# A change to a kernel

A Trainium2 kernel in raw Bass. Each change is traced through the code before it is run; then its result is given, and at the end why.

## The kernel

This version passes the check below. Parts that the changes do not touch are left out, as marked.

~~~python
import concourse.bass as bass
from concourse import mybir
from contextlib import ExitStack
def decoder_kernel(nc: bass.Bass, w, out):
    fp32 = mybir.dt.float32
    bf16 = mybir.dt.bfloat16
    int32 = mybir.dt.int32
    uint8 = mybir.dt.uint8
    ALU = mybir.AluOpType
    ACT = mybir.ActivationFunctionType
    AX = mybir.AxisListType
    B, S, D = w["x"].shape
    DC = w["ctx_768"].shape[2]
    P = 128
    NT = B * S // P
    N = B * S
    HALF = N // 2
    EPS = 1e-5
    CH, HD = 16, 8
# ... lines 20 to 27 stand in the diff
    XATTN1_SCALE = DH1 ** -0.5
    NHP = H1 // 2
    E0 = 8
# ... lines 31 to 33 left out
    NS = 32
    BQ = P // NS
    ROUNDS = 6
# ... lines 37 to 39 left out
    HT = NT // 2
    HB = B // 2
    ctx = ExitStack()
    with ctx:
        def sb(name, shape, dt=fp32):
            return ctx.enter_context(nc.sbuf_tensor(name, shape, dt))
        def sem(name):
            return ctx.enter_context(nc.semaphore(name))
# ... lines 48 to 51 left out
        bank = [ctx.enter_context(nc.psum_tensor(f"bank{i}", [P, 512], fp32)) for i in range(8)]
        X = sb("X", [P, NT, D])
        XN = sb("XN", [P, NT, D])
        XT = sb("XT", [P, N])
# ... lines 56 to 59 left out
        CTXT = sb("CTXT", [DC, N])
        ident = sb("ident", [P, P])
        perm = sb("perm", [P, P], bf16)
        causal = sb("causal", [P, NPAIR, S], bf16)
        onesb = sb("onesb", [P, P], bf16)
        trib = sb("trib", [P, P], bf16)
        em8 = sb("em8", [P, NT, E0])
        jconst = sb("jconst", [P, NC, E1], int32)
# ... lines 68 to 74 stand in the diff
        bv0 = sb("bv0", [P, D])
        W1a = sb("W1a", [P, E0 + 1, D])
# ... lines 77 to 79 left out
        Bn = sb("Bn", [NS, D])
        Cn = sb("Cn", [P, BQ, NS])
        BT = sb("BT", [P, NS])
        CT = sb("CT", [P, BQ, D])
        Apow = sb("Apow", [P, ROUNDS, 2, P])
# ... lines 85 to 88 left out
        Wk1 = sb("Wk1", [DC, H1 * DH1])
# ... lines 90 to 120 stand in the diff
        rO = sb("rO", [P, B, NPAIR])
        K0T = sb("K0T", [P, N])
# ... lines 123 to 144 left out
        add = sb("add", [P, E1], int32)
        eqb = sb("eqb", [P, NT, E1], bf16)
        ST = sb("ST", [P, 2, 2, S])
# ... lines 148 to 155 stand in the diff
        ld_x = pair_of("ld_x")
        ld_ctx = sem("ld_ctx")
        ld_vecs = sem("ld_vecs")
        ld_qkv = sem("ld_qkv")
        ld_x0 = sem("ld_x0")
        ld_bv = sem("ld_bv")
        ld_mask = sem("ld_mask")
        ld_ssm = sem("ld_ssm")
# ... lines 164 to 168 left out
        c_ident = sem("c_ident")
# ... lines 170 to 176 stand in the diff
        xt_psum = pair_of("xt_psum")
        xt_ready = pair_of("xt_ready")
        prep_psum = sem("prep_psum")
        prep_act = sem("prep_act")
        v0_psum = sem("v0_psum")
        v0_ready = sem("v0_ready")
        mask_ready = sem("mask_ready")
        kv_psum = sem("kv_psum")
# ... lines 185 to 202 stand in the diff
        a_scores = sem("a_scores")
# ... lines 204 to 208 left out
        a_norm = sem("a_norm")
        o_psum = pair_of("o_psum")
        o_act = pair_of("o_act")
        o_dve = pair_of("o_dve")
# ... lines 213 to 235 left out
        f_h = sem("f_h")
# ... lines 237 to 242 left out
        s_gelu = pair_of("s_gelu")
# ... lines 244 to 271 left out
        def half(h):
            return slice(h * HALF, (h + 1) * HALF)
# ... lines 274 to 280 stand in the diff
            def tokens(ap):
                return ap.rearrange("b s d -> (b s) d").rearrange("(t p) d -> p t d", p=P)
            for h in range(2):
                sp.dma_start(X[:, tiles(h), :], tokens(w["x"])[:, tiles(h), :]).then_inc(ld_x[h], 16)
            sp.dma_start(Wqkv[:, :], w["L0_attn_qkv_kernel"]).then_inc(ld_qkv, 16)
            sp.dma_start(vecs[0:3, :].rearrange("s (c e) -> s c e", e=HD),
                         w["L0_attn_qkv_bias"].rearrange("o (c s e) -> (o s) c e", s=3, e=HD)).then_inc(ld_vecs, 16)
            for row, name in ((3, "L0_xattn_bq"), (4, "L0_xattn_bk"), (13, "L0_ffn_sb1"), (22, "L0_ffn_sb3")):
                sp.dma_start(vecs[row:row + 1, :], w[name].unsqueeze(0)).then_inc(ld_vecs, 16)
            for row, name in ((5, "L0_ffn_b1"), (14, "L0_ffn_b3"), (23, "L0_ffn_gate_w")):
                sp.dma_start(vecs[row:row + 8, :], w[name]).then_inc(ld_vecs, 16)
            sp.dma_start(CTX[:, :, :], tokens(w["ctx_768"])).then_inc(ld_ctx, 16)
# ... lines 293 to 320 stand in the diff
                sp.dma_start(o_d[h, :, :].rearrange("(c e) (b s) -> e b c s", e=HD, s=S)
                             .rearrange("e b c s -> (e b) c s"), OT2).then_inc(st_o[h], 16)
# ... lines 323 to 331 stand in the diff
                                     ).then_inc(ld_f1, 16)
            for t in range(NT):
                sp.wait_ge(m_done, t + 1)
                sp.dma_start(out.rearrange("b s d -> (b s) d")[t * P:(t + 1) * P, :], X[:, t, :]
                             ).then_inc(st_out, 16)
            sp.wait_ge(st_out, 16 * NT)
        @block.gpsimd
        def _(pool):
            nc.gpsimd.memset(ident[:, :], 0.0).then_inc(c_zero, 1)
            nc.gpsimd.memset(magic[:, :], 0x5f3759df).then_inc(c_magic, 1)
            pool.wait_ge(c_zero, 1)
# ... lines 343 to 362 stand in the diff
            nc.gpsimd.tensor_copy(perm[:, :].rearrange("k (g c t) -> k g c t", g=2, c=CH),
                                  ident[:, :].rearrange("k (g t c) -> k g c t", g=2, c=CH)).then_inc(c_misc, 1)
            for e in range(E0):
# ... lines 366 to 372 stand in the diff
                nc.gpsimd.affine_select(out=part, in_=part, compare_op=ALU.is_ge, fill=-1.0e38, base=0,
                                        pattern=[[0, NPAIR], [-1, S]], channel_multiplier=1).then_inc(c_misc, 1)
            pool.wait_ge(c_misc, 4 + E0 + 2)
            nc.gpsimd.affine_select(out=trib[:, :], in_=trib[:, :], compare_op=ALU.is_gt, fill=0.0, base=0,
                                    pattern=[[1, P]], channel_multiplier=-1).then_inc(c_misc, 1)
# ... lines 378 to 386 stand in the diff
                pool.dma_start(dst[:, E0, :], w[one]).then_inc(ld_f0, 16)
            pool.dma_start(b2a[0:E0, :], w["L0_ffn_b2"]).then_inc(ld_f0, 16)
            pool.dma_start(b2a[E0:E0 + 1, :], w["L0_ffn_sb2"].unsqueeze(0)).then_inc(ld_f0, 16)
# ... lines 390 to 393 left out
            for dst, name in ((gamma, "L1_attn_gamma"), (beta, "L1_attn_beta"), (bo, "L1_xattn_b_o")):
                pool.dma_start(dst[:, :], w[name].partition_broadcast(P)).then_inc(ld_rows, 16)
# ... lines 396 to 407 left out
            for t in range(NT):
                if t % HT == 0:
                    h = t // HT
                    pool.wait_ge(xn_ready[h], 5 * HT)
                    rows = X[:, h * HT:(h + 1) * HT, :]
# ... lines 413 to 416 left out
        C_MISC = 4 + E0 + 2 + 1 + 2
        @block.tensor
        def _(pe):
            mm = nc.tensor.matmul
            def transpose_xn(n, h, b):
                pe.wait_ge(xn_ready[h], HT * (n + 1))
# ... lines 423 to 426 left out
                for t in range(HT):
                    last = nc.tensor.transpose(bank[b][:, t * P:(t + 1) * P], XN[:, h * HT + t, :], ident[:, :])
                last.then_inc(xt_psum[h], 1)
# ... lines 430 to 446 stand in the diff
                for t in range(HT):
# ... lines 448 to 454 stand in the diff
            pe.wait_ge(ld_x0, 48)
# ... lines 456 to 480 stand in the diff
                    pe.wait_ge(pow_ready, 1)
                if n >= 3:
# ... lines 483 to 497 stand in the diff
                    last = nc.tensor.transpose(bank[3 + n % 2][:, p4 * P:(p4 + 1) * P],
                                               Es[:, n % 3, p4 * P:(p4 + 1) * P], ident[:, :])
                last.then_inc(a_tr, 1)
# ... lines 501 to 508 stand in the diff
                    first = (4 * n + p4) * 2 * VW
                    last = mm(bank[5][:, p4 * VN:(p4 + 1) * VN],
                              PTs[:, n % 2, p4 * P:(p4 + 1) * P], att[:, first:first + VN], start=True, stop=True)
                last.then_inc(a_pv, 1)
# ... lines 513 to 520 stand in the diff
                    if pair % 4 == 3:
# ... lines 522 to 529 stand in the diff
                if h == 0:
                    pe.wait_ge(o_act[0], 1)
# ... lines 532 to 554 left out
            def cross0_values(h):
                pe.wait_ge(b_trc[h], 1)
                pe.wait_ge(v0_ready, 2)
                for i in range(HB):
                    u, o, r, t = i // 4, (i // 2) % 2, i % 2, i // 2
                    first = h * HALF + 2 * P + u * P + o * S
# ... lines 561 to 576 left out
            def up0_first(h, e):
# ... lines 578 to 584 stand in the diff
                    pe.wait_ge(f_silu, i - 1)
                mm(bank[i % 2][:, :], W1a[:, e, :], XT[:, half(h)], start=True, stop=True).then_inc(f_h1, 1)
            def up0_third(h, e):
                i = (E0 + 1) * h + e
                if i >= 2:
                    pe.wait_ge(f_h, i - 1)
                mm(bank[2 + i % 2][:, :], W3a[:, e, :], XT[:, half(h)], start=True, stop=True).then_inc(f_h3, 1)
# ... lines 592 to 594 left out
            def down0(h, e):
# ... lines 596 to 602 left out
                for t in range(HT):
                    dst = bank[4 + i % 2][:, t * P:(t + 1) * P]
                    tt = h * HT + t
                    last = mm(dst, hid0[:, i % 2, t * P:(t + 1) * P], W2a[:, e, :], start=True, stop=not shared)
                    if shared:
                        last = mm(dst, combT[:, tt * P:(tt + 1) * P], b2a[:, :], start=False, stop=True)
                last.then_inc(f_out, 1)
# ... lines 610 to 624 stand in the diff
                    tile = HT * h + i
                    last = mm(bank[kv_bank(j)][:, :], CTXT[:, tile * P:(tile + 1) * P], Wv1[:, :], start=True, stop=True)
                last.then_inc(kv_psum, 1)
            def inject(h):
                pe.wait_ge(xt_ready[h], 4)
                for q in range(BQ):
                    first = h * HALF + q * 2 * S
# ... lines 632 to 634 left out
            def widen(h, r):
                k = 2 ** r
                pe.wait_ge(s_state[h], r + 1)
                dst = bank[7][:, 0:2 * S].rearrange("p (b s) -> p b s", s=S)[:, :, k:S]
                mm(dst, Apow[:, r, 1, :], ST[:, h, :, 0:S - k], start=False, stop=(r == ROUNDS - 1),
                   skip_group_check=True).then_inc(s_psum[h], 1)
# ... lines 641 to 646 left out
            def queries1(h, i):
# ... lines 648 to 652 left out
                mm(bank[4 + 2 * h + i % 2][:, :], Wq1[:, i * P:(i + 1) * P], XT[:, half(h)], start=True, stop=True
                   ).then_inc(c_q[h], 1)
# ... lines 655 to 661 stand in the diff
                bias = per_col(maskrow[0:1, t * P:(t + 1) * P], NHP)
                mm(dst[:, :], onesb[0:1, :], bias, start=True, stop=False, skip_group_check=True)
# ... lines 664 to 740 left out
            def prefix():
# ... lines 742 to 744 left out
                for t in range(NT - 1):
                    last = mm(bank[7][:, (t + 1) * E1:NT * E1], onesb[:, :], per_col(eqb[:, t, :], NT - 1 - t),
                              start=False, stop=(t == NT - 2), skip_group_check=True)
                last.then_inc(r_pre, 1)
# ... lines 749 to 773 stand in the diff
# ... lines 774 to 794 left out
            for e in range(E0 + 1):
# ... lines 796 to 817 left out
# ... lines 818 to 831 stand in the diff
                queries1(0, i)
# ... lines 833 to 843 stand in the diff
                    transpose_probs1(t - 1)
# ... lines 845 to 851 stand in the diff
# ... lines 852 to 873 left out
        def _(act):
            AF = nc.scalar.activation
# ... lines 876 to 899 stand in the diff
            act.wait_ge(prep_psum, 4)
            act.wait_ge(c_fill, 4)
            AF(BT[:, :], bank[2][:, 0:NS], ACT.Copy)
            for q in range(BQ):
                rows = slice(q * NS, (q + 1) * NS)
                AF(CT[rows, q, :], bank[2][rows, NS:NS + P], ACT.Copy)
            AF(Apow[:, 0, 1, :], bank[2][:, NS + P:NS + 2 * P], ACT.Copy).then_inc(pow_ready, 1)
# ... lines 907 to 921 stand in the diff
                AF(Es[:, n % 3, :], Es[:, n % 3, :], ACT.Exp, scale=ATTN_SCALE).then_inc(a_exp, 1)
            def copy_probs(n):
# ... lines 924 to 926 left out
                AF(PTs[:, n % 2, :], bank[3 + n % 2][:, :], ACT.Copy).then_inc(a_trc, 1)
# ... lines 928 to 958 left out
            def weigh0(h, e):
# ... lines 960 to 964 left out
                for t in range(HT):
                    tt = HT * h + t
                    last = AF(part0[:, i % 2, t, :], bank[4 + i % 2][:, t * P:(t + 1) * P], ACT.Copy,
                              scale=comb[:, tt, e:e + 1])
                last.then_inc(f_part, 1)
            def keys_values1(j):
                h, i = j // 8, (j % 8) // 2
                act.wait_ge(kv_psum, j + 1)
                dst = K1T[:, i, half(h)] if j % 2 == 0 else V1[:, HT * h + i, :]
                AF(dst, bank[kv_bank(j)][:, :], ACT.Copy).then_inc(kv_ready, 1)
# ... lines 975 to 996 left out
            def gelu(e, f, h):
# ... lines 998 to 1001 left out
                AF(hid[:, e % 2, f, half(h)], bank[i % 4][:, :], ACT.Gelu).then_inc(m_gelu, 1)
# ... lines 1003 to 1006 left out
# ... lines 1007 to 1026 stand in the diff
            for e in range(1, E0 + 1):
# ... lines 1028 to 1042 left out
            for e in range(E0 + 1):
# ... lines 1044 to 1048 left out
                weigh0((0, 1)[e > 0], (e - 1) % (E0 + 1))
# ... lines 1050 to 1072 stand in the diff
                    copy_probs1(t - 1)
# ... lines 1074 to 1095 left out
        def _(dve):
            V = nc.vector
            steps = [0]
            def then(ins):
                steps[0] += 1
                ins.then_inc(v_step, 1)
                dve.wait_ge(v_step, steps[0])
# ... lines 1103 to 1158 left out
            dve.wait_ge(c_magic, 1)
# ... lines 1160 to 1195 stand in the diff
                o = o.rearrange("p q (r v) -> p q r v", r=2)
                then(V.reciprocal(rO[:, n, :].rearrange("p (q r) -> p q r", r=2), o[:, :, :, 2 * HD]))
                inv = rO[:, n, :].rearrange("p (q r) -> p q r", r=2)
                for g2 in range(2):
                    rows = slice(g2 * S, (g2 + 1) * S)
# ... lines 1201 to 1213 left out
            def outputs_by_feature(h):
# ... lines 1215 to 1221 left out
                last.then_inc(o_dve[h], 1)
            def add_attention(h):
# ... lines 1224 to 1238 stand in the diff
                e = E0s[:, h * HALF:h * HALF + 2 * P].rearrange("p (a s) -> p a s", s=S)
                then(V.tensor_reduce(sm[:, NT + h, 0, 0:4], s, AX.X, ALU.max))
                V.tensor_tensor(e, s, per_row(sm[:, NT + h, 0, 0:4], S), ALU.subtract).then_inc(b_sub[h], 1)
# ... lines 1242 to 1394 left out
            for n in range(B + 4):
                if n >= 4:
# ... lines 1397 to 1417 stand in the diff
            ln_moments(1, 1)
# ... lines 1419 to 1549 left out
~~~

## The check

Each version is built for the chip and then run in the instruction-level simulator with its race detector on. The run must end, and the outputs must be finite and agree with the reference within bounds. A version can fail by a data race, a semaphore race, a deadlock, NaN or inf, wrong values, a read of memory that it has not written, or a refusal by the build. The simulator fills memory that was never written with NaN and refuses most reads of bytes that still belong to an earlier tile.

## Change 1, to the kernel above

~~~diff
--- before.py
+++ after.py
@@ -20,8 +20,7 @@
     GT = S // CH
     NPAIR = S // (2 * GT)
     VW = 2 * HD + 1
-    VN = 6 * VW
-    TERMS = 9
+    VN = 2 * VW
     ATTN_SCALE = 1.0 / (2.0 * D) ** 0.5
     XATTN0_SCALE = 1.0 / float(D) ** 0.5
     H1, DH1 = 8, 64
@@ -68,7 +67,6 @@
         magic = sb("magic", [P, HT], int32)
         vecs = sb("vecs", [31, P])
         cols = sb("cols", [P, 31])
-        Wp = sb("Wp", [P, 3, D])
         Wq0 = sb("Wq0", [P, D])
         Wk0 = sb("Wk0", [DC, D])
         Wv0 = sb("Wv0", [DC, D])
@@ -90,31 +88,35 @@
         Wv1 = sb("Wv1", [DC, H1 * DH1])
         Wo1 = sb("Wo1", [P, NHP, D])
         Wqkv = Wo1[:, 0:3, :].rearrange("p a d -> p (a d)")
+        Wp = Wqkv.rearrange("d (c s e) -> d s c e", s=3, e=HD)
         Wg = sb("Wg", [P, E1])
         Wb = sb("Wb", [P, 2 * E1 * F1 * P])
         W1b = Wb[:, 0:E1 * F1 * P].rearrange("p (e f) -> p e f", e=E1)
         W2b = Wb[:, E1 * F1 * P:].rearrange("p (e k d) -> p e k d", e=E1, d=D)
-        QS = Wb[:, 0:3 * N].bitcast(bf16).rearrange("p (s a n) -> p s a n", s=2, a=3)
+        KH = Wb[:, 0:N].rearrange("p (c n t) -> p n c t", c=CH, t=GT)
+        VH = Wb[:, N:2 * N].rearrange("p (c n t) -> p n c t", c=CH, t=GT)
+        QA = Wb[:, 2 * N:4 * N].rearrange("p (g n a) -> p g n a", g=2, a=S)
         masku = sb("masku", [P, N], uint8)
         maskf = sb("maskf", [P, N])
         maskrow = sb("maskrow", [1, N], bf16)
         CTXTM = maskf[0:DC, :]
         QKVT = sb("QKVT", [P, 3, N])
         big = sb("big", [P, 16 * N])
-        Q9 = big[0:TERMS * HD, 0:8 * N].bitcast(bf16).rearrange("p (h n) -> p h n", h=2)
-        K9 = big[0:TERMS * HD, 8 * N:].bitcast(bf16).rearrange("p (h n) -> p h n", h=2)
+        KB = big[:, 8 * N:].rearrange("p (a n k) -> p a n k", a=NPAIR, k=S)
         K1T = big[:, 0:4 * N].rearrange("p (a n) -> p a n", n=N)
         V1 = big[:, 4 * N:8 * N].rearrange("p (t n) -> p t n", t=NT)
         ys = big[:, 8 * N:].rearrange("p (e t d) -> p e t d", e=E1, d=D)
         V2 = sb("V2", [P, CH, S])
+        QH = V2[:, :, :].rearrange("p c s -> p (c s)").rearrange("p (c n t) -> p n c t", c=CH, t=GT)
         VB = B * NPAIR * VW
-        VP = VB + VN - 2 * VW
+        VP = VB
         att = sb("att", [P, VP + 2 * N])
         Vb = att[:, 0:VB].rearrange("p (b q r v) -> p b q r v", b=B, r=2, v=VW)
         Opos = att[:, VP:VP + N].rearrange("p (h a e b) -> p h a e b", h=2, a=NPAIR, e=HD)
-        V2r = att[:, VP + N:VP + 2 * N].rearrange("p (q g r c t) -> p q g r c t", g=2, r=2, t=GT, c=CH)
         OT2 = att[0:S, VP + N:VP + 2 * N].rearrange("p (c s) -> p c s", s=S)
         OT = sb("OT", [P, N])
+        pairs = sb("pairs", [P, NPAIR])
+        evens = sb("evens", [P, 2])
         mx0 = sb("mx0", [P, B, NPAIR])
         Es = sb("Es", [P, 3, 512])
         PTs = sb("PTs", [P, 2, 512])
@@ -148,8 +150,7 @@
         GA = QKVT[:, 2, :].rearrange("p (t d) -> p t d", d=D)
         GB = XN[:, :, :]
         nanm = QKVT[:, 1, :].bitcast(int32).rearrange("p (t d) -> p t d", d=D)
-        qk_d = nc.dram_tensor("qk_scratch", [2, 2, 3, HD, CH, HALF], bf16).ap()
-        v_d = nc.dram_tensor("v_scratch", [P, N], fp32).ap()
+        qkv_d = [nc.dram_tensor(f"{name}_scratch", [P, N], fp32).ap() for name in ("q", "k", "v")]
         o_d = nc.dram_tensor("o_scratch", [2, P, HALF], fp32).ap()
         def pair_of(name):
             return [sem(f"{name}_a"), sem(f"{name}_b")]
@@ -170,7 +171,7 @@
         c_magic = sem("c_magic")
         c_azero = sem("c_azero")
         c_fill = sem("c_fill")
-        c_wp = sem("c_wp")
+        c_heads = sem("c_heads")
         c_misc = sem("c_misc")
         v_step = sem("v_step")
         xn_ready = pair_of("xn_ready")
@@ -185,18 +186,20 @@
         kv_ready = sem("kv_ready")
         pow_psum = sem("pow_psum")
         pow_ready = sem("pow_ready")
-        qk_psum = sem("qk_psum")
-        qk_copied = sem("qk_copied")
-        qk_rest = sem("qk_rest")
-        qk_mid = sem("qk_mid")
-        qk_low = sem("qk_low")
-        v_psum = sem("v_psum")
+        p_psum = pair_of("p_psum")
+        k_copied = sem("k_copied")
+        q_copied = sem("q_copied")
         v_copied = sem("v_copied")
-        st_qk = [pair_of("st_q"), pair_of("st_k")]
-        ld_qk = pair_of("ld_qk")
+        st_k = sem("st_k")
+        st_q = sem("st_q")
         st_v = sem("st_v")
-        ld_v2 = sem("ld_v2")
-        v_order = sem("v_order")
+        ld_kh = sem("ld_kh")
+        ld_qh = sem("ld_qh")
+        ld_vh = sem("ld_vh")
+        kb_dve = sem("kb_dve")
+        kb_act = sem("kb_act")
+        kb_pool = sem("kb_pool")
+        qa_dve = sem("qa_dve")
         v2_psum = sem("v2_psum")
         vb_act = sem("vb_act")
         vb_dve = sem("vb_dve")
@@ -274,7 +277,7 @@
         def tiles(h):
             return slice(h * HT, (h + 1) * HT)
         def kv_bank(j):
-            return j % 4 if j < 13 else 6 + j % 2
+            return 2 + j % 4 if j < 8 else j % 4
         SEARCH = BITS // STEP
         @block.sync
         def _(sp):
@@ -293,28 +296,16 @@
             sp.dma_start(Wk0[:, :], w["L0_xattn_Wk"]).then_inc(ld_x0, 16)
             sp.dma_start(Wv0[:, :], w["L0_xattn_Wv"]).then_inc(ld_x0, 16)
             sp.dma_start(Wq0[:, :], w["L0_xattn_Wq"]).then_inc(ld_x0, 16)
-            for h in range(2):
-                for s in range(2):
-                    sp.wait_ge(qk_low, 2 * h + s + 1)
-                    for a in range(3):
-                        sp.dma_start(qk_d[s, h, a, :, :, :].rearrange("e c n -> c e n"),
-                                     QS[:, s, a, half(h)]).then_inc(st_qk[s][h], 16)
-                if h == 0:
-                    sp.wait_ge(v_copied, 2)
-                    sp.dma_start(v_d, QKVT[:, 2, :]).then_inc(st_v, 16)
-                for s in range(2):
-                    sp.wait_ge(st_qk[s][h], 48)
-                    parts = qk_d[s, h, :, :, :, :].rearrange("a e c n -> a e (c n)")
-                    for j in range(3):
-                        for first, last, at in (((0, 3, 0),) if s == 0 or j == 0 else ((j, 3, 0), (0, j, 3 - j))):
-                            rows = slice((3 * j + at) * HD, (3 * j + at + last - first) * HD)
-                            dst = (Q9, K9)[s][rows, h, :]
-                            sp.dma_start(dst, parts[first:last, :, :].rearrange("a e n -> (a e) n")
-                                         ).then_inc(ld_qk[h], 16)
-                    if h == 0 and s == 0:
-                        sp.wait_ge(st_v, 16)
-                        sp.dma_start(V2[:, :, :], v_d.rearrange("(c e) (b s) -> e b c s", e=HD, s=S)
-                                     .rearrange("e b c s -> (e b) c s")).then_inc(ld_v2, 16)
+            def by_head(s):
+                return qkv_d[s].rearrange("(c e) (h x) -> e h c x", e=HD, x=S).rearrange("e h c x -> (e h) c x")
+            for s, copied, stored in ((1, k_copied, st_k), (0, q_copied, st_q), (2, v_copied, st_v)):
+                sp.wait_ge(copied, 2)
+                sp.dma_start(qkv_d[s], QKVT[:, s, :]).then_inc(stored, 16)
+            for s, stored, dst, loaded in ((1, st_k, Wb[:, 0:N], ld_kh),
+                                           (0, st_q, V2[:, :, :].rearrange("p c s -> p (c s)"), ld_qh),
+                                           (2, st_v, Wb[:, N:2 * N], ld_vh)):
+                sp.wait_ge(stored, 16)
+                sp.dma_start(dst.rearrange("p (c x) -> p c x", x=S), by_head(s)).then_inc(loaded, 16)
             for h in range(2):
                 sp.wait_ge(o_act[h], 1)
                 sp.wait_ge(o_dve[h], 1)
@@ -323,9 +314,8 @@
                 sp.wait_ge(st_o[h], 16)
                 sp.dma_start(OT[:, half(h)], o_d[h, :, :]).then_inc(ld_o[h], 16)
                 if h == 0:
-                    for s in range(2):
-                        for part_h in range(2):
-                            sp.wait_ge(st_qk[s][part_h], 48)
+                    sp.wait_ge(a_scores, B)
+                    sp.wait_ge(v2_psum, 4)
                     sp.dma_start(W1b, w["L1_ffn_W1"].rearrange("e d f -> d e f")).then_inc(ld_f1, 16)
                     for e in range(E1):
                         sp.dma_start(W2b[:, e, :, :], w["L1_ffn_W2"][e, :, :].rearrange("(k p) d -> p k d", p=P)
@@ -343,20 +333,14 @@
             nc.gpsimd.affine_select(out=ident[:, :], in_=ident[:, :], compare_op=ALU.not_equal, fill=1.0, base=0,
                                     pattern=[[-1, P]], channel_multiplier=1).then_inc(c_ident, 1)
             nc.gpsimd.memset(Apow[:, 0, 0, :], 0.0).then_inc(c_azero, 1)
-            pool.wait_ge(ld_qkv, 16)
-            nc.gpsimd.tensor_copy(Wp[:, :, :].rearrange("d s (c e) -> d c s e", e=HD),
-                                  Wqkv[:, :].rearrange("d (c s e) -> d c s e", s=3, e=HD)).then_inc(c_wp, 1)
-            pool.wait_ge(c_azero, 1)
-            for q in range(BQ):
-                pool.dma_start(Apow[q * NS:(q + 1) * NS, 0, 0, q * NS:(q + 1) * NS], w["L1_attn_A"]
-                               ).then_inc(ld_ssm, 16)
-                pool.dma_start(Cn[:, q, :], w["L1_attn_C"]).then_inc(ld_ssm, 16)
-            pool.dma_start(Bn[:, :], w["L1_attn_B"]).then_inc(ld_ssm, 16)
-            pool.dma_start(bv0[:, :], w["L0_xattn_bv"].partition_broadcast(P)).then_inc(ld_bv, 16)
-            nc.gpsimd.memset(causal[:, :, :], 0.0).then_inc(c_fill, 1)
-            nc.gpsimd.memset(trib[:, :], 1.0).then_inc(c_fill, 1)
             nc.gpsimd.memset(att[:, 0:VP], 0.0).then_inc(c_fill, 1)
             nc.gpsimd.memset(CT[:, :, :], 0.0).then_inc(c_fill, 1)
+            nc.gpsimd.memset(causal[:, :, :], 0.0).then_inc(c_fill, 1)
+            pool.wait_ge(xn_ready[1], HT)
+            pool.dma_start(bv0[:, :], w["L0_xattn_bv"].partition_broadcast(P)).then_inc(ld_bv, 16)
+            pool.dma_start(masku[:, :], w["mask_BxS2_bk0"].rearrange("b s -> (b s)").partition_broadcast(P)
+                           ).then_inc(ld_mask, 16)
+            nc.gpsimd.memset(trib[:, :], 1.0).then_inc(c_fill, 1)
             nc.gpsimd.iota(jconst[:, :, :], pattern=[[1, NC], [0, E1]], base=1, channel_multiplier=0).then_inc(c_misc, 1)
             nc.gpsimd.memset(onesb[:, :], 1.0).then_inc(c_misc, 1)
             pool.wait_ge(c_ident, 1)
@@ -366,7 +350,6 @@
                 nc.gpsimd.memset(em8[:, :, e], float(e - E0)).then_inc(c_misc, 1)
             nc.gpsimd.memset(comb[:, :, E0], 1.0).then_inc(c_misc, 1)
             pool.wait_ge(c_fill, 4)
-            pool.wait_ge(c_wp, 1)
             for g2 in range(2):
                 pool.wait_ge(c_misc, 4 + E0 + g2)
                 part = causal[g2 * S:(g2 + 1) * S, :, :]
@@ -378,9 +361,10 @@
             for p2 in range(2):
                 pool.wait_ge(c_misc, 4 + E0 + 3 + p2)
                 nc.gpsimd.memset(Vb[p2 * S:(p2 + 1) * S, :, :, p2, 2 * HD], 1.0).then_inc(c_misc, 1)
-            pool.wait_ge(ld_qk[1], 128)
-            pool.dma_start(masku[:, :], w["mask_BxS2_bk0"].rearrange("b s -> (b s)").partition_broadcast(P)
-                           ).then_inc(ld_mask, 16)
+            pool.wait_ge(c_heads, 1)
+            pool.wait_ge(ld_kh, 16)
+            nc.gpsimd.tensor_scalar(KB[:, NPAIR - 1, :, :].rearrange("p n (c t) -> p n c t", t=GT), KH,
+                                    pairs[:, NPAIR - 1:NPAIR], None, ALU.mult).then_inc(kb_pool, 1)
             for dst, name, one in ((W1a, "L0_ffn_w1", "L0_ffn_sw1"), (W3a, "L0_ffn_w3", "L0_ffn_sw3"),
                                    (W2a, "L0_ffn_w2", "L0_ffn_sw2")):
                 pool.dma_start(dst[:, 0:E0, :], w[name].rearrange("e d f -> d e f")).then_inc(ld_f0, 16)
@@ -430,17 +414,14 @@
             pe.wait_ge(c_ident, 1)
             pe.wait_ge(ld_vecs, 128)
             nc.tensor.transpose(bank[4][:, 0:31], vecs[:, :], ident[0:31, 0:31]).then_inc(prep_psum, 1)
-            pe.wait_ge(c_wp, 1)
+            pe.wait_ge(ld_qkv, 16)
             pe.wait_ge(prep_act, 1)
             for h in range(2):
                 transpose_xn(0, h, h)
                 pe.wait_ge(xt_ready[h], 1)
-                if h == 1:
-                    for g in range(2):
-                        mm(bank[6 + g][:, :], Wp[:, 2, :], XT[:, half(g)], start=True, stop=True).then_inc(v_psum, 1)
-                for s in range(2):
-                    mm(bank[2 + 2 * h + s][:, :], Wp[:, s, :], XT[:, half(h)].rearrange("d (g t) -> d t g", t=GT),
-                       start=True, stop=True).then_inc(qk_psum, 1)
+                for i, s in enumerate((1, 0, 2)):
+                    mm(bank[2 + 3 * h + i][:, :], Wp[:, s, :, :], XT[:, half(h)], start=True, stop=True
+                       ).then_inc(p_psum[h], 1)
             pe.wait_ge(ld_ctx, 16)
             for h in range(2):
                 pe.wait_ge(xt_ready[h], 1)
@@ -448,7 +429,7 @@
                     last = nc.tensor.transpose(bank[h][0:DC, t * P:(t + 1) * P], CTX[:, HT * h + t, :], ident[:, :])
                 last.then_inc(prep_psum, 1)
             pe.wait_ge(ld_ssm, 144)
-            pe.wait_ge(qk_copied, 1)
+            pe.wait_ge(k_copied, 1)
             nc.tensor.transpose(bank[2][:, 0:NS], Bn[:, :], ident[0:NS, 0:NS])
             nc.tensor.transpose(bank[2][:, NS:NS + P], Cn[:, :, :].rearrange("p q n -> p (q n)"), ident[:, :])
             nc.tensor.transpose(bank[2][:, NS + P:NS + 2 * P], Apow[:, 0, 0, :], ident[:, :]).then_inc(prep_psum, 1)
@@ -456,25 +437,23 @@
             pe.wait_ge(prep_act, 3)
             for h in range(2):
                 mm(bank[h][:, :], Wk0[:, :], CTXT[:, half(h)], start=True, stop=True).then_inc(prep_psum, 1)
+            pe.wait_ge(q_copied, 2)
             pe.wait_ge(v_copied, 2)
             for h in range(2):
                 for t in range(HT):
                     last = mm(bank[6 + h][:, t * P:(t + 1) * P], CTXT[:, (HT * h + t) * P:(HT * h + t + 1) * P],
                               Wv0[:, :], start=True, stop=True)
                 last.then_inc(v0_psum, 1)
-            pe.wait_ge(v_order, 4)
-            pe.wait_ge(v0_ready, 2)
-            for g2 in range(2):
-                for p4 in range(4):
-                    src = V2r[:, p4, g2, :, :, :].rearrange("p r c t -> p (r c t)")
-                    last = nc.tensor.transpose(bank[6 + g2][:, p4 * P:(p4 + 1) * P], src, ident[:, :])
+            def transpose_values(g):
+                if g == 0:
+                    pe.wait_ge(ld_vh, 16)
+                if g == 2:
+                    pe.wait_ge(v0_ready, 2)
+                for i in range(4):
+                    src = VH[:, 4 * g + i, :, :].unsqueeze(1).broadcast_to([P, 2, CH, GT])
+                    last = nc.tensor.transpose(bank[4 + g][:, i * P:(i + 1) * P], src, ident[:, :])
                 last.then_inc(v2_psum, 1)
-            def head_cols(t, n, pair, g2):
-                head = (n % HB) * 2 * NPAIR + 2 * pair + g2
-                return t[:, n // HB, :].rearrange("p (s g) -> p s g", s=S)[:, :, head]
             def scores(n):
-                if n % HB == 0:
-                    pe.wait_ge(ld_qk[n // HB], 128)
                 if n == 0:
                     pe.wait_ge(c_misc, C_MISC)
                     pe.wait_ge(prep_act, 5)
@@ -483,15 +462,17 @@
                     pe.wait_ge(a_sub, n - 2)
                 dst = bank[n % 3]
                 mm(dst[:, :], perm[:, :], causal[:, :, :].rearrange("p a (t c) -> p a c t", c=CH), start=True,
-                   stop=False, skip_group_check=True)
-                for pair in range(NPAIR):
-                    for g2 in range(2):
-                        last = mm(dst[g2 * S:(g2 + 1) * S, pair * S:(pair + 1) * S], head_cols(Q9, n, pair, g2),
-                                  head_cols(K9, n, pair, g2), start=False, stop=(pair == NPAIR - 1),
-                                  skip_group_check=True)
-                last.then_inc(a_scores, 1)
+                   stop=False)
+                if n == 0:
+                    pe.wait_ge(kb_dve, 4)
+                    pe.wait_ge(kb_act, 3)
+                    pe.wait_ge(kb_pool, 1)
+                    pe.wait_ge(qa_dve, 2)
+                mm(dst[:, :], QA[:, :, n, :], KB[:, :, n, :], start=False, stop=True).then_inc(a_scores, 1)
             def transpose_probs(n):
                 pe.wait_ge(a_exp, n + 1)
+                if n == 1:
+                    pe.wait_ge(vb_act, 2)
                 if n >= 2:
                     pe.wait_ge(a_trc, n - 1)
                 for p4 in range(4):
@@ -501,8 +482,8 @@
             def weigh_values(n):
                 pe.wait_ge(a_trc, n + 1)
                 if n == 0:
-                    pe.wait_ge(vb_act, 2)
-                    pe.wait_ge(vb_dve, 2)
+                    pe.wait_ge(vb_act, 4)
+                    pe.wait_ge(vb_dve, 4)
                 if n >= 1:
                     pe.wait_ge(a_norm, n)
                 for p4 in range(4):
@@ -513,8 +494,7 @@
             def outputs_by_feature(h):
                 pe.wait_ge(a_norm, HB * (h + 1))
                 if h == 0:
-                    pe.wait_ge(vb_act, 2)
-                    pe.wait_ge(vb_dve, 2)
+                    pe.wait_ge(pow_ready, ROUNDS)
                 for pair in range(NPAIR):
                     last = nc.tensor.transpose(bank[(6, 0)[h] + pair // 4][0:S, (pair % 4) * P:(pair % 4 + 1) * P],
                                                Opos[:, h, pair, :, :].rearrange("p e b -> p (e b)"), ident[:, :])
@@ -522,8 +502,10 @@
                         last.then_inc(o_psum[h], 1)
             def power(r):
                 pe.wait_ge(pow_ready, r)
-                mm(bank[3][:, 0:P], Apow[:, r - 1, 1, :], Apow[:, r - 1, 0, :], start=True, stop=True)
-                mm(bank[3][:, P:2 * P], Apow[:, r - 1, 0, :], Apow[:, r - 1, 1, :], start=True, stop=True
+                if r == 1:
+                    pe.wait_ge(vb_dve, 4)
+                mm(bank[7][:, 0:P], Apow[:, r - 1, 1, :], Apow[:, r - 1, 0, :], start=True, stop=True)
+                mm(bank[7][:, P:2 * P], Apow[:, r - 1, 0, :], Apow[:, r - 1, 1, :], start=True, stop=True
                    ).then_inc(pow_psum, 1)
             def outputs_by_token(h):
                 pe.wait_ge(ld_o[h], 16)
@@ -578,7 +560,9 @@
                 i = (E0 + 1) * h + e
                 if i == 0:
                     pe.wait_ge(ld_f0, 128)
-                    pe.wait_ge(a_norm, B)
+                    pe.wait_ge(o_act[1], 1)
+                    pe.wait_ge(o_dve[1], 1)
+                    pe.wait_ge(kv_ready, 8)
                 if e == 0:
                     pe.wait_ge(xt_ready[h], 3)
                 if i >= 2:
@@ -610,15 +594,12 @@
             def keys_values1(j):
                 h, i = j // 8, (j % 8) // 2
                 if j == 0:
-                    pe.wait_ge(f_h, 2 * (E0 + 1))
                     pe.wait_ge(ld_x1, 64)
                     pe.wait_ge(mask_ready, 3)
-                if 4 <= j < 13:
+                if j == 8:
+                    pe.wait_ge(f_h, 2 * (E0 + 1))
+                if 4 <= j < 8 or j >= 12:
                     pe.wait_ge(kv_ready, j - 3)
-                if j == 14:
-                    pe.wait_ge(s_gelu[1], 1)
-                if j == 15:
-                    pe.wait_ge(kv_ready, 14)
                 if j % 2 == 0:
                     last = mm(bank[kv_bank(j)][:, :], Wk1[:, i * P:(i + 1) * P], CTXTM[:, half(h)], start=True, stop=True)
                 else:
@@ -655,7 +636,7 @@
             def scores1(t):
                 if t % HT == 0:
                     pe.wait_ge(c_qc[t // HT], 4)
-                    pe.wait_ge(kv_ready, 13 if t == 0 else 16)
+                    pe.wait_ge(kv_ready, 16)
                 if t >= 2:
                     pe.wait_ge(c_sub, t - 1)
                 dst = bank[t % 2]
@@ -749,25 +730,33 @@
             for n in range(B + 3):
                 if n < B:
                     scores(n)
+                if n < 2:
+                    transpose_values(2 * n)
+                    transpose_values(2 * n + 1)
                 if 2 <= n < B + 2:
                     transpose_probs(n - 2)
                 if n >= 3:
                     weigh_values(n - 3)
+                if 5 <= n < 5 + ROUNDS - 1:
+                    power(n - 4)
                 if n == HB + 3:
                     outputs_by_feature(0)
-                if n == B + 1:
+                if n == B:
                     outputs_by_token(0)
             outputs_by_feature(1)
-            power(1)
             transpose_xn(1, 0, 7)
-            power(2)
+            keys_values1(0)
+            keys_values1(1)
             cross0_q(0)
+            keys_values1(2)
+            keys_values1(3)
             cross0_scores(0)
-            power(3)
+            keys_values1(4)
+            keys_values1(5)
             cross0_transpose(0)
-            power(4)
+            keys_values1(6)
             cross0_values(0)
-            power(5)
+            keys_values1(7)
             outputs_by_token(1)
             transpose_xn(2, 0, 7)
             up0(0, 0)
@@ -818,14 +807,14 @@
                 if e == 6:
                     read_out(0)
                 down0(1, e)
-            for j in range(8):
+            for j in range(8, 11):
                 keys_values1(j)
             transpose_xn(3, 1, 7)
             inject(1)
             for r in range(ROUNDS):
                 widen(1, r)
                 if r < 5:
-                    keys_values1(8 + r)
+                    keys_values1(11 + r)
             read_out(1)
             transpose_xn(4, 0, 7)
             for i in range(4):
@@ -833,11 +822,6 @@
             for t in range(NT + 3):
                 if t < NT:
                     scores1(t)
-                if t == 1:
-                    for j in range(13, 15):
-                        keys_values1(j)
-                if t == 2:
-                    keys_values1(15)
                 if 2 <= t < NT + 2:
                     weigh_values1(t - 2)
                 if 1 <= t < NT + 1:
@@ -845,7 +829,6 @@
                 if t >= 3:
                     project_out(t - 3)
                 if t == HT - 1:
-                    pe.wait_ge(kv_ready, 16)
                     transpose_xn(4, 1, 6)
                     for i in range(4):
                         queries1(1, i)
@@ -876,24 +859,29 @@
             def copy_xt(n, h, b):
                 act.wait_ge(xt_psum[h], n + 1)
                 AF(XT[:, half(h)], bank[b][:, :], ACT.Copy).then_inc(xt_ready[h], 1)
+            act.wait_ge(c_azero, 1)
+            for q in range(BQ):
+                act.dma_start(Apow[q * NS:(q + 1) * NS, 0, 0, q * NS:(q + 1) * NS], w["L1_attn_A"]
+                              ).then_inc(ld_ssm, 16)
+                act.dma_start(Cn[:, q, :], w["L1_attn_C"]).then_inc(ld_ssm, 16)
+            act.dma_start(Bn[:, :], w["L1_attn_B"]).then_inc(ld_ssm, 16)
             act.wait_ge(prep_psum, 1)
             AF(cols[:, :], bank[4][:, 0:31], ACT.Copy).then_inc(prep_act, 1)
             copy_xt(0, 0, 0)
             act.wait_ge(prep_act, 1)
-            def mid_part(i):
-                act.wait_ge(qk_rest, i + 1)
-                AF(QS[:, i % 2, 1, half(i // 2)], OT[:, (i % 2) * HALF:(i % 2 + 1) * HALF], ACT.Copy
-                   ).then_inc(qk_mid, 1)
-            for i in range(4):
-                h, s = i // 2, i % 2
-                act.wait_ge(qk_psum, i + 1)
-                AF(QKVT[:, s, half(h)], bank[2 + i][:, :], ACT.Identity, bias=cols[:, s:s + 1])
-                AF(QS[:, s, 0, half(h)], bank[2 + i][:, :], ACT.Identity, bias=cols[:, s:s + 1]).then_inc(qk_copied, 1)
-                if i == 1:
-                    copy_xt(0, 1, 1)
-                if i in (1, 3):
-                    mid_part(i - 1)
-                    mid_part(i)
+            def by_head(bank_i):
+                return bank[bank_i][:, :].rearrange("p (n h t) -> p n h t", h=CH, t=GT)
+            def head_rows(s, h):
+                return QKVT[:, s, :].rearrange("p (h n t) -> p n h t", h=CH, t=GT)[:, h * HB:(h + 1) * HB, :, :]
+            act.wait_ge(p_psum[0], 1)
+            AF(head_rows(1, 0), by_head(2), ACT.Identity, bias=cols[:, 1:2]).then_inc(k_copied, 1)
+            copy_xt(0, 1, 1)
+            act.wait_ge(p_psum[0], 3)
+            AF(head_rows(2, 0), by_head(4), ACT.Identity, bias=cols[:, 2:3]).then_inc(v_copied, 1)
+            act.wait_ge(p_psum[1], 1)
+            AF(head_rows(1, 1), by_head(5), ACT.Identity, bias=cols[:, 1:2]).then_inc(k_copied, 1)
+            act.wait_ge(p_psum[1], 3)
+            AF(head_rows(2, 1), by_head(7), ACT.Identity, bias=cols[:, 2:3]).then_inc(v_copied, 1)
             for h in range(2):
                 act.wait_ge(prep_psum, 2 + h)
                 AF(CTXT[:, half(h)], bank[h][0:DC, :], ACT.Copy).then_inc(prep_act, 1)
@@ -907,15 +895,24 @@
             for h in range(2):
                 act.wait_ge(prep_psum, 5 + h)
                 AF(K0T[:, half(h)], bank[h][:, :], ACT.Identity, bias=cols[:, 4:5]).then_inc(prep_act, 1)
-            act.wait_ge(v2_psum, 1)
-            act.wait_ge(c_misc, C_MISC)
-            for p2 in range(2):
-                AF(Vb[p2 * S:(p2 + 1) * S, :, :, p2, 0:HD].rearrange("p b q e -> p q e b"),
-                   bank[6][p2 * S:(p2 + 1) * S, :].rearrange("p (q e b) -> p q e b", q=4, e=HD), ACT.Copy
-                   ).then_inc(vb_act, 1)
+            act.wait_ge(c_heads, 1)
+            act.wait_ge(ld_kh, 16)
+            for a in range(4, 7):
+                AF(KB[:, a, :, :].rearrange("p n (c t) -> p n c t", t=GT), KH, ACT.Copy, scale=pairs[:, a:a + 1]
+                   ).then_inc(kb_act, 1)
+            def value_blocks(g):
+                act.wait_ge(v2_psum, g + 1)
+                act.wait_ge(c_misc, C_MISC)
+                for r in range(2):
+                    rows = slice(r * S, (r + 1) * S)
+                    for g2 in range(2):
+                        last = AF(Vb[rows, 4 * g:4 * g + 4, :, r, g2 * HD:(g2 + 1) * HD],
+                                  bank[4 + g][rows, :].rearrange("p (n e q r g) -> p n q r g e", n=4, e=HD, r=2, g=2
+                                                                 )[:, :, :, r, g2, :], ACT.Copy)
+                    last.then_inc(vb_act, 1)
             def power(r):
                 act.wait_ge(pow_psum, r)
-                AF(Apow[:, r, :, :], bank[3][:, 0:2 * P].rearrange("p (a n) -> p a n", a=2), ACT.Copy
+                AF(Apow[:, r, :, :], bank[7][:, 0:2 * P].rearrange("p (a n) -> p a n", a=2), ACT.Copy
                    ).then_inc(pow_ready, 1)
             def exponentials(n):
                 act.wait_ge(a_sub, n + 1)
@@ -1007,20 +1004,29 @@
             for n in range(B + 2):
                 if n < B:
                     exponentials(n)
+                if n == 0:
+                    value_blocks(0)
+                if n == 1:
+                    value_blocks(2)
                 if n >= 1 and n - 1 < B:
                     copy_probs(n - 1)
+                if 5 <= n < 5 + ROUNDS - 1:
+                    power(n - 4)
                 if n == HB + 4:
                     outputs_by_feature(0)
             outputs_by_feature(1)
-            power(1)
             copy_xt(1, 0, 7)
+            keys_values1(0)
+            keys_values1(1)
             cross0_q(0)
-            power(2)
-            power(3)
+            keys_values1(2)
+            keys_values1(3)
             cross0_exp(0)
+            keys_values1(4)
+            keys_values1(5)
             cross0_copy(0)
-            power(4)
-            power(5)
+            keys_values1(6)
+            keys_values1(7)
             copy_xt(2, 0, 7)
             gate_exp(0)
             silu(0, 0)
@@ -1050,23 +1056,18 @@
                 if e == 3:
                     gate_copy(1)
             weigh0(1, E0)
-            for j in range(8):
+            for j in range(8, 11):
                 keys_values1(j)
             copy_xt(3, 1, 7)
-            for j in range(8, 13):
+            for j in range(11, 16):
                 keys_values1(j)
             gelu_states(1)
             copy_xt(4, 0, 7)
             for i in range(4):
                 queries1(0, i)
             for t in range(NT + 2):
-                if t == 1:
-                    for j in range(13, 15):
-                        keys_values1(j)
                 if t < NT:
                     exponentials1(t)
-                if t == 2:
-                    keys_values1(15)
                 if t >= 2:
                     copy_values1(t - 2)
                 if 1 <= t < NT + 1:
@@ -1160,36 +1161,50 @@
             for h in range(2):
                 dve.wait_ge(ld_x[h], 16)
                 layernorm(0, h)
-            for i in range(4):
-                h, s = i // 2, i % 2
-                dve.wait_ge(qk_copied, i + 1)
-                rest = OT[:, s * HALF:(s + 1) * HALF]
-                if i >= 2:
-                    dve.wait_ge(qk_low, i - 1)
-                V.tensor_tensor(rest, QKVT[:, s, half(h)], QS[:, s, 0, half(h)], ALU.subtract).then_inc(qk_rest, 1)
-                dve.wait_ge(qk_mid, i + 1)
-                V.tensor_tensor(QS[:, s, 2, half(h)], rest, QS[:, s, 1, half(h)], ALU.subtract).then_inc(qk_low, 1)
-                if i == 1:
-                    for g in range(2):
-                        dve.wait_ge(v_psum, g + 1)
-                        V.tensor_scalar(QKVT[:, 2, half(g)], bank[6 + g][:, :], cols[:, 2:3], None, ALU.add
-                                        ).then_inc(v_copied, 1)
+            dve.wait_ge(c_ident, 1)
+            heads = ident[:, :].rearrange("p (e a g) -> p e a g", e=HD, g=2)
+            then(V.tensor_reduce(pairs[:, :], heads.rearrange("p e a g -> p a e g"), AX.XY, ALU.add))
+            V.tensor_reduce(evens[:, :], heads.rearrange("p e a g -> p g e a"), AX.XY, ALU.add).then_inc(c_heads, 1)
+            for h in range(2):
+                dve.wait_ge(prep_act, 1)
+                dve.wait_ge(p_psum[h], 2)
+                V.tensor_scalar(QKVT[:, 0, :].rearrange("p (h n t) -> p n h t", h=CH, t=GT)[:, h * HB:(h + 1) * HB, :, :],
+                                bank[3 + 3 * h][:, :].rearrange("p (n h t) -> p n h t", h=CH, t=GT),
+                                cols[:, 0:1], None, ALU.add).then_inc(q_copied, 1)
+            def mask_context():
+                dve.wait_ge(ld_mask, 16)
+                V.tensor_copy(maskf[:, :], masku[:, :]).then_inc(mask_ready, 1)
+                dve.wait_ge(mask_ready, 1)
+                V.tensor_scalar(maskrow[:, :], maskf[0:1, :], 1.0, 2.0 ** 127, ALU.subtract, ALU.mult
+                                ).then_inc(mask_ready, 1)
+                dve.wait_ge(mask_ready, 2)
+                dve.wait_ge(prep_act, 3)
+                V.tensor_tensor(CTXTM, CTXT[:, :], CTXTM, ALU.mult).then_inc(mask_ready, 1)
+            mask_context()
             dve.wait_ge(ld_bv, 16)
             for h in range(2):
                 dve.wait_ge(v0_psum, h + 1)
                 V.tensor_tensor(V0[:, tiles(h), :], bank[6 + h][:, :].rearrange("p (t d) -> p t d", d=D),
                                 per_col(bv0[:, :], HT), ALU.add).then_inc(v0_ready, 1)
-            dve.wait_ge(ld_v2, 16)
+            dve.wait_ge(c_heads, 1)
+            dve.wait_ge(ld_kh, 16)
+            for a in range(4):
+                V.tensor_scalar(KB[:, a, :, :].rearrange("p n (c t) -> p n c t", t=GT), KH, pairs[:, a:a + 1], None,
+                                ALU.mult).then_inc(kb_dve, 1)
+            dve.wait_ge(ld_qh, 16)
             for g2 in range(2):
-                for p2 in range(2):
-                    src = V2[:, :, :].rearrange("p c (q r g t) -> p q r g c t", r=2, g=2, t=GT)[:, :, p2, g2, :, :]
-                    V.tensor_copy(V2r[:, :, g2, p2, :, :], src).then_inc(v_order, 1)
-            dve.wait_ge(v2_psum, 2)
-            dve.wait_ge(c_misc, C_MISC)
-            for p2 in range(2):
-                V.tensor_copy(Vb[p2 * S:(p2 + 1) * S, :, :, p2, HD:2 * HD].rearrange("p b q e -> p q e b"),
-                              bank[7][p2 * S:(p2 + 1) * S, :].rearrange("p (q e b) -> p q e b", q=4, e=HD)
-                              ).then_inc(vb_dve, 1)
+                V.tensor_scalar(QA[:, g2, :, :].rearrange("p n (c t) -> p n c t", t=GT), QH, evens[:, g2:g2 + 1], None,
+                                ALU.mult).then_inc(qa_dve, 1)
+            def value_blocks(g):
+                dve.wait_ge(v2_psum, g + 1)
+                dve.wait_ge(c_misc, C_MISC)
+                for r in range(2):
+                    rows = slice(r * S, (r + 1) * S)
+                    for g2 in range(2):
+                        last = V.tensor_copy(Vb[rows, 4 * g:4 * g + 4, :, r, g2 * HD:(g2 + 1) * HD],
+                                             bank[4 + g][rows, :].rearrange("p (n e q r g) -> p n q r g e", n=4, e=HD, r=2,
+                                                                            g=2)[:, :, :, r, g2, :])
+                    last.then_inc(vb_dve, 1)
             def normalise(n):
                 dve.wait_ge(a_pv, n + 1)
                 o = bank[5][:, 0:4 * VN].rearrange("p (q v) -> p q v", q=4)[:, :, 0:2 * VW]
@@ -1224,15 +1239,6 @@
                 dve.wait_ge(x_psum[h], 1)
                 then(V.tensor_tensor(X[:, tiles(h), :], bank[6][:, :].rearrange("p (t d) -> p t d", d=D),
                                      X[:, tiles(h), :], ALU.add))
-            def mask_context():
-                dve.wait_ge(ld_mask, 16)
-                V.tensor_copy(maskf[:, :], masku[:, :]).then_inc(mask_ready, 1)
-                dve.wait_ge(mask_ready, 1)
-                V.tensor_scalar(maskrow[:, :], maskf[0:1, :], 1.0, 2.0 ** 127, ALU.subtract, ALU.mult
-                                ).then_inc(mask_ready, 1)
-                dve.wait_ge(mask_ready, 2)
-                dve.wait_ge(prep_act, 3)
-                V.tensor_tensor(CTXTM, CTXT[:, :], CTXTM, ALU.mult).then_inc(mask_ready, 1)
             def cross0_sub(h):
                 dve.wait_ge(b_scores[h], 1)
                 s = bank[6][:, 0:2 * P].rearrange("p (a s) -> p a s", s=S)
@@ -1397,21 +1403,24 @@
                     normalise(n - 4)
                 if n < B:
                     subtract_max(n)
+                if n == 0:
+                    value_blocks(1)
+                if n == 1:
+                    value_blocks(3)
                 if n == HB + 4:
                     outputs_by_feature(0)
-                if n == B + 1:
+                if n == B:
                     add_attention(0)
                     ln_moments(1, 0)
-                if n == B + 2:
+                if n == B + 1:
                     root_guess(0)
                     root_third(0)
-                if n == B + 3:
+                if n == B + 2:
                     root_second(0)
             ln_apply(1, 0)
             outputs_by_feature(1)
             cross0_sub(0)
             cross0_prob(0)
-            mask_context()
             cross0_add(0)
             layernorm(2, 0)
             add_attention(1)
~~~

### Trace

1. The diff in order.
 - `VN = 2 * VW`; `TERMS` goes. `Wp` becomes a strided view of `Wqkv`.
 - `KH`, `VH`, `QA` are views of `Wb`; `QH` of `V2`; `KB` of `big[:, 8N:]`; `V2r`, `Q9`, `K9`, `QS` go; `pairs`, `evens` are new.
 - DRAM scratch: `qkv_d`, three fp32 tensors. New semaphores `p_psum`, `k/q_copied`, `st_k`, `st_q`, `ld_kh/qh/vh`, `kb_*`, `qa_dve`, `c_heads`.
 - `kv_bank` is now 2..5 for j<8 and 0..3 afterwards.
 - SP: store and reload by head; new guard before `W1b`. Pool: reordered memsets, earlier mask load, one `KB` block. ACT takes the `ld_ssm` DMAs.
 - PE: three projections per half, `transpose_values`, one `QA`/`KB` matmul per `scores(n)`, `power` in bank 7, first eight `keys_values1` early. ACT and DVE follow; `mask_context` moves early.

2. Sizes. `HT*P` fills a 512-column bank, so HT=4, NT=8, N=1024. The NPAIR*S bias fills a bank: S=64, B=16, GT=4, NPAIR=8, HB=8. VW=17, VN=34, VB=16*8*17=2176. `ys` gives E1=8, so `Wb` is 2N*F1 wide; the old 3N view implies F1≥2, so `QA` at 2N:4N fits. SBUF shrinks: `Wp` leaves and `att` gets shorter.

3. Layout. ACT and DVE write `QKVT[:, s]` as (h n t), h being the token group. The reload puts (e h) on partitions; DRAM strides e=1024 and h=64 with 16 h merge exactly into one dimension. `KH` is then [p,n,c,t], with keys (c t). Old `head_cols` took head = (n%HB)*16+2*pair+g2 and order (c t), which matches h=(a g). `pairs[p,a]` sums identity over e and g, giving 1 where p's pair is a; `evens` does so for g. `QA[:, :, n, :]` (128 columns g,q) against `KB[:, :, n, :]` (a,k) sums only the head (a,g). The values are right. Does fp32 lose against the three bf16 terms? No, nothing is split now.

4. Values. `transpose_values(g)` duplicates (c t) twice into rows r, columns (e q r g). `value_blocks` takes `[:, :, :, r, g2, :]` into `Vb[rows, 4g:4g+4, :, r, ...]`, q=4. Rows r hold only pair parity r; the ones column and the zero blocks stay from Pool. `weigh_values` reads 34 columns from (4n+p4)*34, ending at exactly 2176.

5. First banks. h=0: K, Q, V in 2, 3, 4; h=1: 5, 6, 7. Is bank 4 still holding the column transpose? `pe.wait_ge(prep_act, 1)` closes it. Bank 2 is reused after `k_copied` 1; banks 6 and 7 after `q_copied` 2 and `v_copied` 2. Bank 5 goes to `transpose_values(1)`: `ld_vh` follows SP's wait on `k_copied` 2, so its reader is done. ACT reads `p_psum` at 1 and 3, DVE at 2, in PE's order 1, 0, 2.

6. Is `Wqkv` overwritten by the later `Wo1` load? The loading line is not printed. If Pool issues it after its weight loads, `pool.wait_ge(ld_kh, 16)` precedes it; SP issues that load only after waiting `v_copied` 2, hence after `p_psum[1]` 3.

7. Blocks and masks. `kb_dve` gets 4 (a=0..3), `kb_act` 3 (a=4..6), `kb_pool` 1 (a=7), `qa_dve` 2; the waits at n==0 match. Pool touches SBUF only, as the Trainium skill's PSUM page demands. `pairs` is complete before `c_heads`, because `then` waits. `c_fill` still sums to 4; Pool's `xn_ready[1]` wait depends on DVE layernorm only. `ld_ssm` is 4*2+1=9 DMAs, 144, and the Apow DMA waits `c_azero`.

8. Value banks 4..7 against attention. `vb_act` rises per r: 2 per block, 4 in all; `vb_dve` likewise.
 - `transpose_probs(1)` in bank 4 waits `vb_act` 2.
 - `weigh_values(0)` in bank 5 waits both at 4.
 - Banks 6 and 7 wait `v0_ready` 2.

 Deadlock at n=0, 1? ACT n=0 needs `a_sub` 1 then `v2_psum` 1; PE n=0 gives scores and both transposes. ACT n=1 needs `v2_psum` 3, from PE n=1. PE n=3 needs `vb_dve` 4, from DVE n=1. No cycle.

9. `power` at n=5..9 in bank 7. r=1 waits `vb_dve` 4, the last readers. PE n=6, `power(2)`, needs ACT's `power(1)` at n=5, which follows `copy_probs(4)`, whose transpose is earlier in PE n=6. `pow_ready` ends at 1+5=6; `outputs_by_feature(0)` at n=11 waits ROUNDS=6 before banks 6 and 7.

10. n==B. PE `outputs_by_token(0)` at 16 follows `weigh_values(13)`, which needs `a_norm` 13, given by `normalise(12)` at the start of DVE n=16, before `add_attention(0)`. `ld_o[0]` depends on iteration 12. No cycle.

11. `Wb` overwrite. Removed: the `st_qk` waits. Added: `a_scores` B and `v2_psum` 4. The first covers QA, and through PE's `kb_*`/`qa_dve` waits the KH readers; the second covers VH.

12. Early `keys_values1`, banks 2..5. Bank 2's last scores (n=14), banks 3 and 4 (`a_trc` 16) and bank 5 (`a_norm` 16) are all waited for before `outputs_by_feature(1)` ends. j=4..7 wait `kv_ready` j-3. `up0` waits `kv_ready` 8 and `o_act[1]`/`o_dve[1]` for banks 0 and 1. Cross-attention bank choices are partly unprinted; its printed reads use bank 6. Later, j=8 waits `f_h` 18, j≥12 waits `kv_ready` j-3, and `scores1` waits 16. `mask_ready` 3 is met early on DVE, needing `prep_act` 3, which no later DVE step gates.

13. The removed `s_gelu[1]` wait served kv in bank 6. `transpose_xn(4, 1, 6)` still waits `xn_ready[1]` at 20, a layernorm fed by the state output; the arithmetic between is left out.

14. Weighed: the riskiest access is the early kv traffic in banks 2..5, closed by `pe.wait_ge(a_norm, HB * (h + 1))` before it and `pe.wait_ge(kv_ready, 8)` after. The four-dimensional broadcast source of the transpose is a smaller build risk; the Trainium skill does not say. No fault follows from the printed lines; the forecast is a pass.

Verdict before the run: it passes the check (chance of passing: 75 in 100).

### Result

The version was refused by the build.

~~~text
AssertionError: matmul: the stationary operand (lhsT) lowers to [[512, 128], [24, 16], [1, 8]], which must be a [K, M] pattern with exactly one free dimension (got 3 dims including the partition dim); slice or rearrange lhsT so its free dims merge (the compiler back end: "RHS AP can only have one free dimension")
  line 1556, in kernel: decoder_kernel(nc, w, out)
  line 402, in decoder_kernel: @block.tensor
  line 423, in _: mm(bank[2 + 3 * h + i][:, :], Wp[:, s, :, :], XT[:, half(h)], start=True, stop=True
~~~

## Trying a fix

The message says that lhsT of the projection matmul lowers to two free dimensions, [24, 16] and [1, 8]; a stationary operand may have one. The line `Wp = Wqkv.rearrange("d (c s e) -> d s c e", s=3, e=HD)` set it off: for fixed s, e has step 1 and c has step 3*8 = 24, not 8. A packed copy is needed, since the 128 output rows are that operand's columns. The same slip stands twice more. `QA[:, :, n, :]` steps g by 16*64 = 1024 over 64 elements, which putting n outermost mends. The data of `transpose` is the stationary side of in.T @ identity, and `VH[...].broadcast_to` has steps 0, 64 and 1. It needs a packed copy too; the tail of `att` is exactly 2N wide and idle until `normalise(0)`.

~~~diff
--- before.py
+++ after.py
@@ -89,5 +89,5 @@
         Wo1 = sb("Wo1", [P, NHP, D])
         Wqkv = Wo1[:, 0:3, :].rearrange("p a d -> p (a d)")
-        Wp = Wqkv.rearrange("d (c s e) -> d s c e", s=3, e=HD)
+        Wp = sb("Wp", [P, 3, D])
         Wg = sb("Wg", [P, E1])
         Wb = sb("Wb", [P, 2 * E1 * F1 * P])
@@ -96,5 +96,5 @@
         KH = Wb[:, 0:N].rearrange("p (c n t) -> p n c t", c=CH, t=GT)
         VH = Wb[:, N:2 * N].rearrange("p (c n t) -> p n c t", c=CH, t=GT)
-        QA = Wb[:, 2 * N:4 * N].rearrange("p (g n a) -> p g n a", g=2, a=S)
+        QA = Wb[:, 2 * N:4 * N].rearrange("p (n g a) -> p g n a", g=2, a=S)
         masku = sb("masku", [P, N], uint8)
         maskf = sb("maskf", [P, N])
@@ -114,4 +114,5 @@
         Vb = att[:, 0:VB].rearrange("p (b q r v) -> p b q r v", b=B, r=2, v=VW)
         Opos = att[:, VP:VP + N].rearrange("p (h a e b) -> p h a e b", h=2, a=NPAIR, e=HD)
+        VD = att[:, VP:VP + 2 * N].rearrange("p (n x) -> p n x", x=P)
         OT2 = att[0:S, VP + N:VP + 2 * N].rearrange("p (c s) -> p c s", s=S)
         OT = sb("OT", [P, N])
@@ -173,4 +174,6 @@
         c_fill = sem("c_fill")
         c_heads = sem("c_heads")
+        c_wp = sem("c_wp")
+        v_order = sem("v_order")
         c_misc = sem("c_misc")
         v_step = sem("v_step")
@@ -334,4 +337,7 @@
                                     pattern=[[-1, P]], channel_multiplier=1).then_inc(c_ident, 1)
             nc.gpsimd.memset(Apow[:, 0, 0, :], 0.0).then_inc(c_azero, 1)
+            pool.wait_ge(ld_qkv, 16)
+            nc.gpsimd.tensor_copy(Wp[:, :, :].rearrange("d s (c e) -> d c s e", e=HD),
+                                  Wqkv[:, :].rearrange("d (c s e) -> d c s e", s=3, e=HD)).then_inc(c_wp, 1)
             nc.gpsimd.memset(att[:, 0:VP], 0.0).then_inc(c_fill, 1)
             nc.gpsimd.memset(CT[:, :, :], 0.0).then_inc(c_fill, 1)
@@ -351,4 +357,5 @@
             nc.gpsimd.memset(comb[:, :, E0], 1.0).then_inc(c_misc, 1)
             pool.wait_ge(c_fill, 4)
+            pool.wait_ge(c_wp, 1)
             for g2 in range(2):
                 pool.wait_ge(c_misc, 4 + E0 + g2)
@@ -415,5 +422,5 @@
             pe.wait_ge(ld_vecs, 128)
             nc.tensor.transpose(bank[4][:, 0:31], vecs[:, :], ident[0:31, 0:31]).then_inc(prep_psum, 1)
-            pe.wait_ge(ld_qkv, 16)
+            pe.wait_ge(c_wp, 1)
             pe.wait_ge(prep_act, 1)
             for h in range(2):
@@ -421,5 +428,5 @@
                 pe.wait_ge(xt_ready[h], 1)
                 for i, s in enumerate((1, 0, 2)):
-                    mm(bank[2 + 3 * h + i][:, :], Wp[:, s, :, :], XT[:, half(h)], start=True, stop=True
+                    mm(bank[2 + 3 * h + i][:, :], Wp[:, s, :], XT[:, half(h)], start=True, stop=True
                        ).then_inc(p_psum[h], 1)
             pe.wait_ge(ld_ctx, 16)
@@ -447,10 +454,9 @@
             def transpose_values(g):
                 if g == 0:
-                    pe.wait_ge(ld_vh, 16)
+                    pe.wait_ge(v_order, 2)
                 if g == 2:
                     pe.wait_ge(v0_ready, 2)
                 for i in range(4):
-                    src = VH[:, 4 * g + i, :, :].unsqueeze(1).broadcast_to([P, 2, CH, GT])
-                    last = nc.tensor.transpose(bank[4 + g][:, i * P:(i + 1) * P], src, ident[:, :])
+                    last = nc.tensor.transpose(bank[4 + g][:, i * P:(i + 1) * P], VD[:, 4 * g + i, :], ident[:, :])
                 last.then_inc(v2_psum, 1)
             def scores(n):
@@ -469,5 +475,6 @@
                     pe.wait_ge(kb_pool, 1)
                     pe.wait_ge(qa_dve, 2)
-                mm(dst[:, :], QA[:, :, n, :], KB[:, :, n, :], start=False, stop=True).then_inc(a_scores, 1)
+                mm(dst[:, :], QA[:, :, n, :].rearrange("p g a -> p (g a)"), KB[:, :, n, :], start=False, stop=True
+                   ).then_inc(a_scores, 1)
             def transpose_probs(n):
                 pe.wait_ge(a_exp, n + 1)
@@ -1196,4 +1203,8 @@
                 V.tensor_scalar(QA[:, g2, :, :].rearrange("p n (c t) -> p n c t", t=GT), QH, evens[:, g2:g2 + 1], None,
                                 ALU.mult).then_inc(qa_dve, 1)
+            dve.wait_ge(ld_vh, 16)
+            for r in range(2):
+                V.tensor_copy(VD[:, :, r * S:(r + 1) * S].rearrange("p n (c t) -> p n c t", t=GT), VH
+                              ).then_inc(v_order, 1)
             def value_blocks(g):
                 dve.wait_ge(v2_psum, g + 1)
~~~

All three stationary operands become one run of 128 columns. `v_order` 2 orders both copies before the transposes, and `v2_psum` 4 is waited for by DVE before `normalise(0)` rewrites the tail of `att`. `Wp` adds 384 columns, which the kernel before the change also held, with a longer `att`. The risks are an unprinted user of that tail, and races or build refusals in the rest of the large change, which this first refusal hid. Chance of passing: 66 in 100.

The patched version failed with a data race.

~~~text
RaceCondition: Serialization hazard (Pool instruction with Q7 core 0 writing SBUF partitions 64-79 then Pool instruction with Q7 core 4 writing SBUF partitions 64-79): the earlier instruction is Pool instruction #33 and engine Pool is only synchronized with Pool instructions through #32 when the current instruction issues; two Q7 cores both reading, or both writing, the same 16 SBUF partitions at the same time can corrupt data and hang the Pool engine (seen on trn2 hardware). Make the Pool engine wait for the earlier instruction's completion before it issues the current one.
Earlier instruction:
I-163 :  PL Memset wait:S[c_misc]>=16 out=[dt.float32@att_set+270369:[[4224, 64], [34, 64]]] mode=Const constant=1065353216  update:S[c_misc]++1
Current instruction:
[cut]
~~~

### A second try, on top of the first

The build refusal of the first try is gone; a hazard that it hid now shows, and change 1 brought it. Pool instruction #33 is the second ones memset into `Vb`, p2=1, which waits for `c_misc` 16. Its operand starts at partition 64, so Q7 core 0 writes partitions 64-79. The current instruction is cut off. The next printed Pool compute is the full-height `tensor_scalar` into `KB`, in which core 4 writes those partitions. Its waits, `c_heads` 1 and `ld_kh` 16, say nothing of Pool's own memset. Before the change only a mask DMA was printed there. A repair has to make Pool wait for that memset: `c_misc` reaches 4+E0+5 = 17 with it. The earlier half-height fills are each followed by such a wait.

~~~diff
--- before.py
+++ after.py
@@ -369,4 +369,5 @@
                 pool.wait_ge(c_misc, 4 + E0 + 3 + p2)
                 nc.gpsimd.memset(Vb[p2 * S:(p2 + 1) * S, :, :, p2, 2 * HD], 1.0).then_inc(c_misc, 1)
+            pool.wait_ge(c_misc, 4 + E0 + 5)
             pool.wait_ge(c_heads, 1)
             pool.wait_ge(ld_kh, 16)
~~~

The count of 17 equals `C_MISC`, which PE, ACT and DVE already wait for, and every increment comes from Pool instructions placed before this wait. It therefore adds no cycle, and it orders the memset before the `KB` block. What remains is a further fault hidden so far: an unprinted user of `big` or of the tail of `att`, a bank in the left-out cross-attention, or a value error. Chance of passing: 71 in 100.

The patched version passed the check.

The run confirms that the last patch clears the Pool hazard and that the change passes with the patches of both tries, of which the first gives up the `Wp` view; the patched version was not run on a chip. The wait cures the fault with exactly the order needed, giving up no part of the change, only an overlap between two Pool instructions. The wait could also stand directly before the `tensor_scalar`. No run tested the `QA` and `VD` hunks alone, so no run shows either to be needed; that both are rests on the rule in the build's message.

## Why change 1 failed

The build's rule for a stationary operand decides the first failure. Before change 1, `Wp` was its own tile, `sb("Wp", [P, 3, D])`, and each slice of it was one run of 128 elements.

The race follows a second rule, stated by its message: two Q7 cores must not both read, or both write, the same 16 partitions at the same time. The Trainium skill's page "GPSIMD Engine Reference" states that consecutive Pool instructions are no barrier between the Q7 cores. The cores are counted from the start partition of the operand, as the message shows: in the memset that starts at partition 64, core 0 writes partitions 64-79. A half-height instruction that starts at partition 64 and a full-height one therefore give the same 16 partitions to different cores, and Pool must wait between them. Before the change, the instructions printed next after the last half-height memset were DMAs, and no compute instruction followed it directly.

On a chip. The build refuses this version, so no program exists and nothing reaches a chip.

The trace in hindsight. Step 1 recorded that "`Wp` becomes a strided view of `Wqkv`", but no later step worked out its access pattern: step 5 went straight to banks and semaphores, and step 6 asked only whether `Wqkv` is overwritten.

Step 3 read `QA[:, :, n, :]` as "128 columns g,q" and settled its values without its steps. Step 14 named the broadcast transpose source "a smaller build risk" and left it there, though the data operand of `out = in.T @ identity` is the stationary one. The patched version has neither. Step 14's closing "No fault follows from the printed lines" was false: the lines that define `Wqkv`, `Wp` and `QA` are printed, and their steps and counts can be read from them.

Step 7 checked the counts of `kb_pool` and `c_fill`, and that Pool stays in SBUF. It did not compare the start partition of the `KB` block with that of the memset before it, although both lines are printed.

To carry over. When a change replaces a packed tile by a rearranged view, write the step and count of each axis of every matmul stationary operand and transpose source, and check that all the free axes merge into one. When it adds a Pool compute instruction, compare its start partition with that of each earlier Pool compute instruction whose completion Pool has not yet waited for, and look for a wait between the two if they differ and the partition ranges overlap.
